# A change to a kernel

A Trainium2 kernel in raw Bass. Each change is traced through the code before it is run; then its result is given, and at the end why.

## The inputs

From the reference program:

~~~python
kernel_name = 'mk_flamingo_gated_d4_seqx_r8_7a48c4'
~~~

The reference program's inputs, by name, type and shape:

~~~text
x: float32 [8, 128, 128]
ctx_1024: float32 [8, 77, 128]
mask_Bx1xS2_ik0: int32 [8, 1, 77]
mask_Bx1xSxS2_ik1: int32 [8, 1, 128, 77]
g_xattn: float32 [4]
g_ffn: float32 [4]
L0_xattn_Wu: float32 [128, 32]
L0_xattn_Wv: float32 [128, 32]
L0_ffn_gate_w: float32 [8, 128]
L0_ffn_wg: float32 [8, 128, 176]
L0_ffn_wu: float32 [8, 128, 176]
L0_ffn_wd: float32 [8, 176, 128]
L0_ffn_swg: float32 [128, 352]
L0_ffn_swu: float32 [128, 352]
L0_ffn_swd: float32 [352, 128]
L1_xattn_Wq: float32 [128, 128]
L1_xattn_bq: float32 [128]
L1_ffn_ln_g: float32 [128]
L1_ffn_ln_b: float32 [128]
L1_ffn_router_w: float32 [128, 8]
L1_ffn_up_W: float32 [8, 128, 512]
L1_ffn_up_b: float32 [8, 512]
L1_ffn_down_W: float32 [8, 512, 128]
L1_ffn_down_b: float32 [8, 128]
L1_ffn_spec0_W: float32 [2, 512, 512]
L1_ffn_spec0_b: float32 [2, 512]
L1_ffn_ln0_g: float32 [2, 512]
L1_ffn_ln0_b: float32 [2, 512]
L1_ffn_spec1a_W: float32 [2, 512, 256]
L1_ffn_spec1a_b: float32 [2, 256]
L1_ffn_spec1b_W: float32 [2, 256, 512]
L1_ffn_spec1b_b: float32 [2, 512]
L1_ffn_ln1_g: float32 [2, 512]
L1_ffn_ln1_b: float32 [2, 512]
L1_ffn_spec2_W: float32 [2, 512, 512]
L1_ffn_spec2_b: float32 [2, 512]
L2_xattn_W: float32 [128, 256]
L2_xattn_b: float32 [128]
L2_ffn_w_gate: float32 [352, 128]
L2_ffn_w_up: float32 [352, 128]
L2_ffn_w_down: float32 [128, 352]
L3_xattn_Wq: float32 [8, 8]
L3_xattn_Wk: float32 [8, 8]
L3_xattn_Wv: float32 [8, 8]
L3_xattn_Wo: float32 [128, 128]
L3_xattn_bo: float32 [128]
L3_ffn_router_w: float32 [128, 8]
L3_ffn_router_b: float32 [8]
L3_ffn_w1: float32 [8, 128, 512]
L3_ffn_b1: float32 [8, 512]
L3_ffn_w2: float32 [8, 512, 128]
L3_ffn_b2: float32 [8, 128]
~~~

## The kernel

This version passes the check below. Parts that the changes do not touch are left out, as marked.

~~~python
import numpy as np
import concourse.bass as bass
from concourse import mybir
from contextlib import ExitStack
B, S, D = 8, 128, 128
T = B * S
KC = 77
NH, DK = 16, 8
R0 = 32
E = 8
HALF = 512
TH = HALF // S
I0 = 176
# ... lines 14 to 16 left out
QB = 16
EPS = 1e-5
MASKED = -1.0e30
RAWCOLS, WCOLS = 3072, 6144
# ... lines 21 to 26 stand in the diff
    for n in range(max(len(x) + i for i, x in enumerate(lists))):
        for i, x in enumerate(lists):
            if 0 <= n - i < len(x):
                out.append(x[n - i])
    return out
def plan():
    areas = []
    at = dict(raw=0)
    def area(unit, kind, base, cols, rows=128):
        raw = at["raw"] if at["raw"] + cols <= RAWCOLS else 0
        at["raw"] = raw + cols
        areas.append(dict(unit=unit, kind=kind, base=base, cols=cols, rows=rows, raw=raw, n=len(areas)))
# ... lines 39 to 59 left out
        return dict(kind=kind, layer=layer, e=e, h=h, i=i, unit=unit, **more)
    def strips(unit, kinds=None):
        out = []
        for a in areas:
            if a["unit"] == unit and (kinds is None or a["kind"] in kinds):
                n = -(-a["cols"] // HALF)
                for k in range(n):
                    c0, c1 = a["cols"] * k // n, a["cols"] * (k + 1) // n
                    out.append(dict(kind="split", layer=None, unit=unit, area=a, c0=c0, c1=c1, last=k == n - 1))
        return out
    def group(kind, layer, e, h, n, **more):
        return [piece(kind, layer, e, h, i, **more) for i in range(n)]
    route = lambda: [dict(kind="route", part=k) for k in range(5)]
# ... lines 73 to 89 stand in the diff
        g = group("down", layer, e, h, 4, buf=buf)
        turned = [piece("wgt", layer, e, k, 0) for k in range(2)]
        spread = lambda h: [piece("spread", layer, e, h, 0)]
# ... lines 93 to 97 left out
    def with_weighing(order):
        out, seen, due = [], set(), []
        for s in order:
# ... lines 101 to 106 left out
            elif due and s["kind"] in JOBS:
                s = due.pop(0)
                out.append(piece("weigh", s["layer"], s["e"], s["h"], 0))
        return out + [piece("weigh", s["layer"], s["e"], s["h"], 0) for s in due]
# ... lines 111 to 117 stand in the diff
        nxt = up(e + 1, 0) if e + 1 < E else []
        if e + 1 >= E:
            new = []
        elif e % 4 == 2:
            new = strips(E0P + e + 1)
        elif e % 4 == 3:
            new = strips(E0P + e + 1, ("up", "down"))
        else:
            new = strips(E0P + e + 1)
        if e % 4 == 2 and e + 2 < E:
            new = new + strips(E0P + e + 2, ("inner",))
        q = []
# ... lines 130 to 136 stand in the diff
            o += weave(spec("turn", 1, 4, buf=3, hi="act"), down(e, 0), nxt[:2])
            o += weave(nxt[2:], down(e, 1))
        elif e % 4 == 1:
# ... lines 140 to 153 left out
    for n in range(len(x) + 2):
# ... lines 155 to 158 left out
        more = strips(E0P + E + n // 2 + 2) if n % 2 == 0 and n // 2 + 2 < E else []
# ... lines 160 to 162 left out
    for layer in (1, 3):
        order[layer] = with_weighing(order[layer])
# ... lines 165 to 167 left out
    for layer in (0, 1, 3):
# ... lines 169 to 216 left out
def program(nc, a, out):
# ... lines 218 to 220 left out
    BEFORE, ORDER, READERS, SLOT_FREE, AREAS = plan()
    NRING = len(RING)
    LAST0, LAST1, LAST3 = ORDER[0][-1], ORDER[1][-1], ORDER[3][-1]
    def group(ring, g):
        return ring[:, (g % 3) * GH * KC:(g % 3 + 1) * GH * KC]
    def area_source(r):
        u, kind = r["unit"], r["kind"]
# ... lines 228 to 235 left out
        layer, e = (1, u - E0P) if u < E0P + E else (3, u - E0P - E)
# ... lines 237 to 255 left out
    with ctx:
# ... lines 257 to 260 left out
        X = sb("X", [128, B, D])
        XN = sb("XN", [128, B, D])
        XT = sb("XT", [128, T])
# ... lines 264 to 267 left out
        CT = sb("CT", [128, B * KC])
# ... lines 269 to 280 left out
        G = sb("G", [128, 4, HALF])
        turned_at = nc.sbuf_base
        SN = sb("SN", [128, 2, 4 * HALF])
        XM = nc.alloc_sbuf_tensor_at("XM", [128, B, D], fp32, offset=turned_at + 4 * 2 * NH * KC)
# ... lines 285 to 287 left out
        BDK = nc.alloc_sbuf_tensor_at("BDK", [128, 2, NH * KC], fp32, offset=turned_at)
        HID = [(H1h[:, 0, :], H1l[:, 0, :]), (H1h[:, 1, :], H1l[:, 1, :]),
               (H2h[:, 0, :], H2l[:, 0, :]), (H2h[:, 1, :], H2l[:, 1, :])]
# ... lines 291 to 305 stand in the diff
        QC = ATT[:, 1024:2048]
        QD = ATT[:, 2048:3072]
        XQ = ATT2[:, 0:T]
# ... lines 309 to 311 left out
        ident = sb("ident", [128, 128])
# ... lines 313 to 322 left out
        WQ1 = sb("WQ1", [128, D])
        BQ1 = sb("BQ1", [128, 1])
        LNG = sb("LNG", [128, 2])
# ... lines 326 to 364 left out
        QS = sb("QS", [128, 2, 64])
        PS = [ctx.enter_context(nc.psum_tensor(f"PS{i}", [128, HALF], fp32)) for i in range(8)]
        in_x, in_ctx, in_first, in_small = sem("in_x"), sem("in_ctx"), sem("in_first"), sem("in_small")
# ... lines 368 to 374 left out
        var_ready, rstd_ready, xn_ready = sem("var_ready"), sem("rstd_ready"), sem("xn_ready")
        xnt_full, xt_ready = sem("xnt_full"), sem("xt_ready")
        xth_ready, xtl_ready = sem("xth_ready"), sem("xtl_ready")
# ... lines 378 to 381 left out
        q_full, q_ready = sem("q_full"), sem("q_ready")
# ... lines 383 to 386 left out
        pt_full, pt_act, pt_dve, o_full, o_done = sem("pt_full"), sem("pt_act"), sem("pt_dve"), sem("o_full"), sem("o_done")
# ... lines 388 to 393 left out
        y0_full, y0_copied, y_turned = sem("y0_full"), sem("y0_copied"), sem("y_turned")
# ... lines 395 to 397 left out
        split_done, down_full, down_free = sem("split_done"), sem("down_full"), sem("down_free")
# ... lines 399 to 405 left out
        def copied_out(g):
            return (pt_dve, g // NG + 1) if g % NG == NG - 1 else (pt_act, (NG - 1) * (g // NG) + g % NG + 1)
# ... lines 408 to 418 left out
        def weights(r, c0, c1, rows=None):
# ... lines 420 to 427 left out
        SMALL = [
# ... lines 429 to 449 left out
        SMALL_IN = 16 * len(SMALL)
# ... lines 451 to 484 left out
        def _(pool):
# ... lines 486 to 506 left out
            def rstd(*steps):
                for k in steps:
                    h = NORM_HALF[k]
                    c = slice(TH * h, TH * h + TH)
                    pool.wait_ge(var_ready, k + 1)
                    g.tensor_tensor(RSTD[:, c], VE[:, c], MHALF[:, c], ALU.pow).then_inc(rstd_ready, 1)
# ... lines 513 to 516 left out
                g.tensor_tensor(lo, RAW[0:r["rows"], r["raw"] + s["c0"]:r["raw"] + s["c1"]], hi.bitcast(fp32),
                                ALU.subtract).then_inc(lo_done, 1)
# ... lines 519 to 533 left out
            def prepare(layer):
                for s in BEFORE[layer]:
                    low_part(s)
            def head_keys(layer, kt, some):
                first = 0 if layer == 1 else B
                for b in some:
                    b += first
                    if b >= 2:
                        pool.wait_ge(s_full, NG * (b - 1))
                    keys = kt[:, (b - first) * KC:(b - first + 1) * KC].rearrange("p (o k) -> p o k", o=1)
                    heads = HM[:, :].rearrange("p (h o) -> p h o", o=1)
                    g.tensor_tensor(BDK[:, b % 2, :].rearrange("p (h k) -> p h k", h=NH),
                                    keys.to_broadcast([128, NH, KC]), heads.to_broadcast([128, NH, KC]),
                                    ALU.mult).then_inc(bdk_ready, 1)
# ... lines 548 to 555 left out
            step(g.memset(V1[:, :, :], 1.0))
            g.tensor_copy(V1[:, :, :].rearrange("k b (h d) -> k b h d", h=NH)[:, :, :, 0:DK],
                          CTX[:, :, :].rearrange("k b (h d) -> k b h d", h=NH)).then_inc(v1_ready, 1)
# ... lines 559 to 568 stand in the diff
            mixture(1)
            rstd(10, 11)
            prepare(3)
# ... lines 572 to 579 left out
        def _(act):
            s = nc.scalar
            for dst, src in FIRST:
# ... lines 583 to 609 stand in the diff
                    if kind == "wgt":
                        act.wait_ge(ring_full, j + 1)
                        copy(WGT[:, h * HALF:(h + 1) * HALF], bank[0:96, :]).then_inc(act_freed, 1)
                    elif kind == "spread":
# ... lines 614 to 617 left out
                        copy(WB[:, (d % 2) * HALF:(d % 2 + 1) * HALF], bank[:, :]).then_inc(act_freed, 1)
                    elif kind == "gate_up":
# ... lines 620 to 623 left out
                        s.activation(G[:, k % 4, 0:2 * I0], bank[:, 0:2 * I0], ACT.Silu).then_inc(act_freed, 1)
                    elif kind == "turn0":
                        act.wait_ge(ring_full, j + 1)
                        rows = 128 if i < 2 else 2 * I0 - 256
                        copy(HID[s_["buf"]][0][0:rows, i * HALF:(i + 1) * HALF], bank[0:rows, :]).then_inc(act_high, 1)
                    else:
# ... lines 630 to 633 left out
                        scale = 1.0
                        if layer == 3:
                            func, bias = ACT.Relu, FB3[:, 4 * e + i:4 * e + i + 1]
                        elif kind == "up":
                            func, bias = ACT.Gelu, UB1[:, 4 * e + i:4 * e + i + 1]
                        elif kind == "spec1a":
                            func, bias = ACT.Gelu, SB1[:, 2 * (e // 4) + i:2 * (e // 4) + i + 1]
                        elif kind == "spec2":
                            func, bias = ACT.Gelu, SB1[:, 4 + 4 * (e // 4) + i:5 + 4 * (e // 4) + i]
                        else:
                            at = 8 * (e % 4) + 4 * (e // 4) + i
                            func = ACT.Gelu if e % 4 == 0 else ACT.Identity
                            scale, bias = LG1[:, at:at + 1], LB1[:, at:at + 1]
                        last = s.activation(G[:, k % 4, :], bank[:, :], func, bias=bias, scale=scale)
                        if s_["hi"] == "act":
                            last = s.activation(HID[s_["buf"]][0][:, i * HALF:(i + 1) * HALF], bank[:, :], func,
                                                bias=bias, scale=scale)
                        last.then_inc(act_freed, 1)
            def attention(first, scale):
                g0 = first * NG
                for i in range(B * NG + EVAC_LAG):
# ... lines 655 to 661 stand in the diff
                        if i >= 3:
                            act.wait_ge(pt_full, g - 2)
# ... lines 664 to 669 stand in the diff
            for i in range(2):
                act.wait_ge(ctxt_full, i + 1)
                copy(CT[:, i * 4 * KC:(i + 1) * 4 * KC], PS[4 + i][:, 0:4 * KC]).then_inc(ct_ready, 1)
            act.wait_ge(in_first, 16 * len(FIRST))
            s.activation(TG[:, :], GB[:, :], ACT.Tanh).then_inc(tg_ready, 1)
            for i in range(2):
                act.wait_ge(a0_up, i + 1)
                copy(VP0[:, i * 4 * KC:(i + 1) * 4 * KC], PS[2 + i][0:R0, 0:4 * KC]).then_inc(a0_upc, 1)
            turned(0)
            for i in range(2):
                act.wait_ge(a0_up, i + 3)
                copy(U0T[:, i * HALF:(i + 1) * HALF], PS[i][0:R0, :]).then_inc(a0_upc, 1)
            for i in range(2):
                act.wait_ge(a0_sub, i + 1)
                c = slice(i * 4 * KC, (i + 1) * 4 * KC)
                s.activation(PB[:, c], SUB[:, c], ACT.Exp, scale=float(R0) ** -0.5).then_inc(a0_exp, 1)
            for i in range(2):
                act.wait_ge(a0_pt, i + 1)
                copy(PT[:, i * HALF:(i + 1) * HALF], PS[6 + i][0:KC, :]).then_inc(a0_ptc, 1)
            def gate(n):
                act.wait_ge(dif_ready, n + 1)
# ... lines 691 to 706 stand in the diff
                copy(K3T[:, i * 4 * KC:(i + 1) * 4 * KC], PS[2 + i][:, 0:4 * KC]).then_inc(k3_ready, 1)
            for i in range(2):
                act.wait_ge(v3_full, i + 1)
# ... lines 710 to 730 left out
            for p in range(B // 2):
                if p + 1 < B // 2:
                    silu(p + 1)
                for t in (2 * p, 2 * p + 1):
                    m = 3 * S * (t % 2)
                    act.wait_ge(f2_t, t + 1)
                    copy(HQT[:, m:m + 2 * S], PS[4 + t % 2][:, 0:2 * S])
                    copy(HQT[0:I2 - 256, m + 2 * S:m + 3 * S], PS[4 + t % 2][0:I2 - 256, 2 * S:3 * S]).then_inc(f2_tc, 1)
# ... lines 739 to 745 stand in the diff
            mixture(2, 3)
        @block.vector
        def _(dve):
# ... lines 749 to 755 left out
            def now(ins):
                step(ins)
                settle()
            def tg(i):
                return TG[:, i:i + 1]
            def moments(h, src):
                for t in range(TH * h, TH * h + TH):
                    step(v.bn_stats(ST[:, t, :], src[:, t, :]))
            def variances(n, h):
                settle()
                for t in range(TH * h, TH * h + TH):
                    step(v.bn_aggr(MV[:, t, :], ST[:, t, :]))
                settle()
                c = slice(TH * h, TH * h + TH)
                v.tensor_scalar(VE[:, c], MV[:, c, 1], EPS, None, ALU.add).then_inc(var_ready, 1)
            def stats(n, h, src):
                moments(h, src)
                variances(n, h)
            def scaled(n, h, src, dst):
                dve.wait_ge(rstd_ready, NORM_STEP[n, h] + 1)
                for t in range(TH * h, TH * h + TH):
                    v.tensor_scalar(dst[:, t, :], src[:, t, :], MV[:, t, 0:1], RSTD[:, t:t + 1],
                                    ALU.subtract, ALU.mult).then_inc(xn_ready, 1)
            def norm(n, src, dst, arrive=None):
                for h in range(2):
                    if arrive:
                        arrive(h)
                    stats(n, h, src)
                for h in range(2):
                    scaled(n, h, src, dst)
            def low_of_xt(n, halves=range(2)):
                for h in halves:
                    dve.wait_ge(xth_ready, 2 * n + h + 1)
                    c = slice(h * HALF, (h + 1) * HALF)
                    v.tensor_tensor(XTl[:, c], XT[:, c], XTh[:, c].bitcast(fp32), ALU.subtract).then_inc(xtl_ready, 1)
            def high_part(s):
                r = s["area"]
                if s["strip"] == r["first"]:
                    dve.wait_ge(loaded[r["n"]], 16 * len(area_loads(r)))
                    if r["after_unit"] is not None:
                        unit_used(dve, r["after_unit"])
                hi, _ = weights(r, s["c0"], s["c1"])
                v.tensor_copy(hi, RAW[0:r["rows"], r["raw"] + s["c0"]:r["raw"] + s["c1"]]).then_inc(hi_done, 1)
            def prepare(layer):
                for s in BEFORE[layer]:
                    high_part(s)
# ... lines 802 to 853 left out
            def mixture(n, layer):
# ... lines 855 to 887 left out
                for s in ORDER[layer]:
                    kind, i, j = s["kind"], s.get("i"), s["job"]
                    h, e = s.get("h"), s.get("e")
                    ready, late = late, []
# ... lines 892 to 899 left out
                    elif kind == "gate_up":
                        bank = ring_bank(layer, j + 1)
# ... lines 902 to 905 left out
                        if e == 0:
                            parts = [(0, 2 * I0, tg(4))]
                        else:
                            x = t * E + 2 * e - 2
# ... lines 910 to 916 stand in the diff
                        bank = ring_bank(layer, j)
                        rows = 128 if i < 2 else 2 * I0 - 256
                        hi, lo = (m[0:rows, i * HALF:(i + 1) * HALF] for m in HID[s["buf"]])
                        dve.wait_ge(act_high, s["hid"])
                        v.tensor_tensor(lo, bank[0:rows, :], hi.bitcast(fp32), ALU.subtract).then_inc(split_done, 1)
                    elif kind in ("up", "spec1a", "spec2", "turn"):
                        hi, lo = (m[:, i * HALF:(i + 1) * HALF] for m in HID[s["buf"]])
                        full = G[:, s["g"] % 4, :]
# ... lines 925 to 927 left out
                        v.tensor_tensor(lo, full, hi.bitcast(fp32), ALU.subtract).then_inc(split_done, 1)
                    elif kind in ("spec0", "spec1b"):
                        tile_stats(s)
                        late = [s]
                        if i == TH - 1:
                            for m in ready:
                                tile_scale(m)
# ... lines 935 to 944 stand in the diff
                    now(v.tensor_tensor(stream(h), PS[6 + h][:, :], stream(h), ALU.add))
                return arrive
            def gated(full, bank, gain):
                def arrive(h):
                    dve.wait_ge(full, h + 1)
                    now(v.scalar_tensor_tensor(stream(h), PS[bank + h][:, :], gain, stream(h), ALU.mult, ALU.add))
                return arrive
            def stream_plus_norm(h):
                xn = XN[:, TH * h:TH * h + TH, :].rearrange("p b d -> p (b d)")
                return v.scalar_tensor_tensor(stream(h), xn, tg(5), stream(h), ALU.mult, ALU.add)
            def first_half_normed(i):
# ... lines 956 to 961 left out
                elif i == 6:
                    dve.wait_ge(xn_ready, TH * (NORM_STEP[3, 0] + 1))
# ... lines 964 to 970 left out
            def attention(first, layer):
                g0 = first * NG
                def bank(g):
                    return PS[g % 3][:, 0:GH * KC].rearrange("p (h k) -> p h k", h=GH)
                def peak(g):
                    dve.wait_ge(s_full, g + 1)
                    v.tensor_reduce(MX[:, (g % 4) * GH:(g % 4 + 1) * GH], bank(g), AX.X, ALU.max).then_inc(max_done, 1)
                def below(g):
# ... lines 979 to 981 left out
                    top = MX[:, (g % 4) * GH:(g % 4 + 1) * GH].rearrange("p (h o) -> p h o", o=1)
                    v.tensor_tensor(group(SUB, g).rearrange("p (h k) -> p h k", h=GH), bank(g),
# ... lines 984 to 990 stand in the diff
                    now(v.reciprocal(RC[:, :], o[:, :, DK]))
                    t = b - first
# ... lines 993 to 999 left out
                    v.tensor_tensor(dst.rearrange("p (h d) -> p h d", h=NH), o[:, :, 0:DK],
                                    rc[:, :].rearrange("p (h o) -> p h o", o=1).to_broadcast([128, NH, DK]),
                                    ALU.mult).then_inc(o_done, 1)
                    if layer == 1:
                        dve.wait_ge(o_done, b + 1)
                        step(v.tensor_tensor(X[:, t, :], X[:, t, :], TMP, ALU.add))
                for i in range(B * NG + WEIGH_LAG):
# ... lines 1007 to 1014 left out
                    g = g0 + i - WEIGH_LAG + 1
                    if g >= g0 and g % NG == NG - 1:
                        weighted(g // NG)
# ... lines 1018 to 1023 stand in the diff
                nb = n // QB
                p = slice(0, parts)
# ... lines 1026 to 1036 left out
            def scaled_back(dst, n, parts=128, scratch=None):
# ... lines 1038 to 1041 left out
                scale = QS[p, 0, 0:nb].rearrange("p (b o) -> p b o", o=1).to_broadcast([parts, nb, QB])
# ... lines 1043 to 1086 left out
            def weighted_values(h):
                dve.wait_ge(a0_o, h + 1)
                for t in range(TH):
                    b = TH * h + t
                    step(v.scalar_tensor_tensor(X[:, b, :], PS[h][:, t * D:(t + 1) * D], RC[:, b:b + 1], X[:, b, :],
                                                ALU.mult, ALU.add))
                settle()
# ... lines 1094 to 1109 stand in the diff
                                       WQK[:, m * DK:(m + 1) * DK].rearrange("p (o e) -> p o e", o=1).to_broadcast([128, NH, DK]),
                                       HM[:, :].rearrange("p (h o) -> p h o", o=1).to_broadcast([128, NH, DK]), ALU.mult)
# ... lines 1112 to 1121 left out
            for h in range(2):
                dve.wait_ge(xn_ready, 6 * B + TH * (h + 1))
# ... lines 1124 to 1155 left out
            for h in range(2):
                dve.wait_ge(y_turned, 4 + h + 1)
                v.tensor_tensor(stream(h), PS[6 + h][:, :], stream(h), ALU.add).then_inc(x_done, 1)
        @block.tensor
        def _(pe):
            t_ = nc.tensor
            def mm(o, l, r, start=True, stop=True):
                return t_.matmul(o, l, r, start=start, stop=stop)
            def mm3(o, l, r, start, stop):
                mm(o, l[0], r[0], start, False)
                mm(o, l[0], r[1], False, False)
                return mm(o, l[1], r[0], False, stop)
# ... lines 1168 to 1180 stand in the diff
                for t in range(B):
                    if t % TH == 0:
                        pe.wait_ge(xt_ready, 2 * k + t // TH + 1)
                    last = mm(PS[4][:, t * E:(t + 1) * E], XT[:, t * S:(t + 1) * S], w)
                last.then_inc(logit_full, 1)
            def mixture(n, layer, first_xtl):
                start = ORDER[layer][0]["job"]
                def ring(j):
# ... lines 1189 to 1203 stand in the diff
                    x = (XTh[:, h * HALF:(h + 1) * HALF], XTl[:, h * HALF:(h + 1) * HALF])
                    def cols(pair, c0, n, p=128):
                        return tuple(m[0:p, c0:c0 + n] for m in pair)
                    def use(kind):
                        r = area_of(u, kind)
                        if i == 0:
                            pe.wait_ge(lo_done, r["ready"])
                        return r
                    if kind == "gate_up":
                        if i == 0:
                            pe.wait_ge(xtl_ready, first_xtl + h + 1)
                        xt = cols(x, i * S, S)
                        for m, name in enumerate(("gate", "up")):
                            w = weights(use(name), 0, 2 * I0)
                            mm3(ring(j + m)[:, 0:2 * I0], xt, w, True, True).then_inc(ring_full, 1)
                    elif kind == "turn0":
                        rows = 128 if i < 2 else 2 * I0 - 256
                        if i == 0:
                            pe.wait_ge(dve_freed, max(m["dve"] for m in ORDER[0] if m["kind"] == "gate_up"
                                                      and m["e"] == e and m["h"] == h))
# ... lines 1224 to 1230 stand in the diff
                            use("down")
                            use("down_rest")
                        pe.wait_ge(split_done, hidden_ready(u, h, ("turn0",), i))
                        rows = 128 if i < 2 else 2 * I0 - 256
                        w = weights(area_of(u, "down"), i * D, (i + 1) * D) if i < 2 else weights(area_of(u, "down_rest"), 0, D)
                        first, last = e == 0 and i == 0, e == E0P - 1 and i == 2
                        ins = mm3(PS[4 + h][:, :], w, cols(HID[s["buf"]], i * HALF, HALF, rows), first, last)
                        if last:
                            ins.then_inc(y0_full, 1)
                    elif kind == "up":
                        w = weights(use("up"), i * 128, (i + 1) * 128)
                        pe.wait_ge(xtl_ready, first_xtl + h + 1)
                        mm3(ring(j)[:, :], w, x, True, True).then_inc(ring_full, 1)
                    elif kind in ("spec1a", "spec2"):
                        width = F2 if kind == "spec1a" else F1
                        r = use("inner")
                        o = ring(j)
                        for f in range(4):
                            if i == 0:
                                pe.wait_ge(split_done, hidden_ready(u, h, ("up",), f))
                            at = f * width + i * 128
# ... lines 1252 to 1291 left out
                    elif kind == "down":
                        r = use("down")
                        d = s["down"] if i == 3 else s["down"] + 1
                        kinds = ("up",) if layer == 3 or e % 4 == 3 else ("spec2", "turn")
                        pe.wait_ge(split_done, hidden_ready(u, h, kinds, i))
# ... lines 1297 to 1301 left out
                        last = mm3(PS[4 + d % 2][:, :], weights(r, i * D, (i + 1) * D), cols(HID[s["buf"]], i * HALF, HALF),
                                   i == 0, i == 3)
                        if i == 3:
# ... lines 1305 to 1313 stand in the diff
                        last.then_inc(y_turned, 1)
            def attention(first, mb):
                g0 = first * NG
                def scores(g):
                    b, t = g // NG, g // NG - first
                    if g % NG == 0:
                        pe.wait_ge(bdk_ready, b + 1)
                    if g - g0 >= 3:
# ... lines 1322 to 1336 stand in the diff
                    b, t = g // NG, g // NG - first
                    pe.wait_ge(*copied_out(g))
                    if g % NG == 0 and t >= 2:
                        pe.wait_ge(o_done, b - 1)
                    for m in range(GH):
                        h = (g % NG) * GH + m
                        c = slice(h * (DK + 1), (h + 1) * (DK + 1))
                        at = (g % 3) * HALF + m * S
                        last = mm(PS[6 + b % 2][:, c], PT[:, at:at + S], V1[:, t, c])
# ... lines 1346 to 1351 stand in the diff
                        keep_clock(3)
                    if g0 <= g0 + i - TURN_LAG < g0 + B * NG:
                        transposes(g0 + i - TURN_LAG)
                    if i >= VALUE_LAG:
                        values(g0 + i - VALUE_LAG)
                    if first and i == B * NG + 1:
                        pe.wait_ge(sub_done, g0 + B * NG - 2)
                        heads_turned(0, PS[2])
                    if i >= B * NG + 2:
                        pe.wait_ge(sub_done, g0 + B * NG)
# ... lines 1362 to 1367 stand in the diff
                    b = TH * h + t
                    last = t_.transpose(bank[:, t * S:(t + 1) * S], ON[:, b * D:(b + 1) * D], ident[:, :])
# ... lines 1370 to 1388 left out
            for i in range(2):
                pe.wait_ge(ct_ready, i + 1)
                mm(PS[2 + i][0:R0, 0:4 * KC], Wv[:, :], CT[:, i * 4 * KC:(i + 1) * 4 * KC]).then_inc(a0_up, 1)
            turn(0, *normed(0, XN))
            for i in range(2):
                pe.wait_ge(xt_ready, i + 1)
                mm(PS[i][0:R0, :], Wu[:, :], XT[:, i * HALF:(i + 1) * HALF]).then_inc(a0_up, 1)
# ... lines 1396 to 1409 left out
                    last.then_inc(a0_o, 1)
            keep_clock(8)
# ... lines 1412 to 1430 stand in the diff
            pe.wait_ge(bd3_ready, 1)
            for i in range(2):
                mm(PS[2 + i][:, 0:4 * KC], BD3[:, 1, :], CT[:, i * 4 * KC:(i + 1) * 4 * KC]).then_inc(k3_full, 1)
# ... lines 1434 to 1477 left out
            for p in range(B // 2):
                if p + 1 < B // 2:
                    up2(p + 1)
                if p == 0:
                    pe.wait_ge(xt_ready, 12)
# ... lines 1483 to 1489 left out
                for t in (2 * p, 2 * p + 1):
                    pe.wait_ge(f2_tc, t + 1)
                    for c in range(3):
                        k = min(128, I2 - 128 * c)
                        at = 3 * S * (t % 2) + c * S
# ... lines 1495 to 1498 left out
            turn(6, *normed(7, XN))
            for i in range(2):
# ... lines 1501 to 1507 stand in the diff
            keep_clock(8)
            turn(7, *normed(8, XN), halves=(0,))
# ... lines 1510 to 1512 left out
GH = 4
NG = NH // GH
NORM_STEP = {(n, h): 2 * n + h for n in range(9) for h in range(2)}
# ... lines 1516 to 1558 left out
~~~

## The check

Each version is built for the chip and then run in the instruction-level simulator with its race detector on. The run must end, and the outputs must be finite and agree with the reference within bounds. A version can fail by a data race, a semaphore race, a deadlock, NaN or inf, wrong values, a read of memory that it has not written, or a refusal by the build. The simulator fills memory that was never written with NaN and refuses most reads of bytes that still belong to an earlier tile.

## Change 1, to the kernel above

~~~diff
--- before.py
+++ after.py
@@ -21,6 +21,8 @@
 E0P = 5
 U0COLS = 4 * I0 + 3 * D
 RING = (0, 1, 2, 3, 6, 7)
+HELD = ("y_copy", "y_back", "y_sum", "y_stats", "y_scale", "x_turn", "x_copy", "q_up", "q_copy",
+        "late_scale", "late_stats", "late_norm")
 JOBS = ("up", "spec0", "spec1a", "spec1b", "spec2", "turn", "wgt", "spread")
 def weave(*lists):
     out = []
@@ -73,17 +75,29 @@
     second = [dict(kind="second")]
     order = {0: [], 1: [], 3: []}
     before = {0: strips(0), 1: strips(E0P), 3: strips(E0P + E) + strips(E0P + E + 1)}
-    x = [(p, h) for p in range(E0P) for h in range(2)]
+    x = [(0, 0), (0, 1)] + [(p, h) for h in range(2) for p in range(1, E0P)]
+    chain = lambda *kinds: [dict(kind=k) for k in kinds]
     for n in range(len(x) + 2):
-        a = group("gate_up", 0, *x[n], TH) if n < len(x) else []
-        b = group("turn0", 0, *x[n - 1], 3, buf=(n - 1) % 4) if 1 <= n <= len(x) else []
+        a = group("gate_up", 0, *x[n], TH, slot=n % 2) if n < len(x) else []
+        b = group("turn0", 0, *x[n - 1], 3, buf=(n - 1) % 4, slot=(n - 1) % 2) if 1 <= n <= len(x) else []
         c = group("down0", 0, *x[n - 2], 3, buf=(n - 2) % 4) if n >= 2 else []
-        more = strips(n // 2 + 1) if n % 2 == 0 and n // 2 + 1 < E0P else []
+        more = strips(n + 1) if n + 1 < E0P else []
         if n == 0:
             k = route()
             order[0] += k[0:1] + a[0:2] + k[1:2] + a[2:3] + k[2:3] + a[3:4] + k[3:4] + more
         elif n == 1:
-            order[0] += a[0:1] + k[4:5] + weave(a[1:], b, c)
+            order[0] += a[0:1] + k[4:5] + weave(a[1:], b, c, more)
+        elif n == E0P + 2:
+            order[0] += weave(a, b, c) + chain("y_copy")
+        elif n == E0P + 3:
+            u = weave(a, b, c)
+            order[0] += u[:3] + chain("y_back") + u[3:6] + chain("y_sum") + u[6:8] + chain("y_stats") + u[8:]
+        elif n == E0P + 4:
+            u = weave(a, b, c)
+            order[0] += u[:4] + chain("y_scale") + u[4:8] + chain("x_turn", "x_copy") + u[8:]
+        elif n == E0P + 5:
+            u = weave(a, b, c)
+            order[0] += u[:2] + chain("q_up", "q_copy") + u[2:]
         else:
             order[0] += weave(a, b, c, more)
     def down_of(layer, e, h, buf):
@@ -111,7 +125,8 @@
     up = lambda e, h: group("up", 1, e, h, 4, buf=h + (2 if e % 4 == 3 else 0), hi="act")
     down = lambda e, h: down_of(1, e, h, h + 2)
     o = order[1]
-    o += up(0, 0) + second
+    u, s = up(0, 0), group("spec0", 1, 0, 0, TH)
+    o += u[0:1] + chain("late_scale") + u[1:2] + chain("late_stats") + u[2:4] + chain("late_norm") + s[0:2] + second
     wq = [dict(kind="quantise", layer=1, i=i) for i in range(7)]
     for e in range(E):
         spec = lambda kind, h, n, **m: group(kind, 1, e, h, n, **m)
@@ -130,7 +145,7 @@
         if e in (2, 6):
             q, wq = wq[:4], wq[4:]
         if e % 4 == 0:
-            o += weave(spec("spec0", 0, TH), up(e, 1), new[:4])
+            o += weave(s[2:] if e == 0 else spec("spec0", 0, TH), up(e, 1), new[:4])
             k = route() if e == 0 else []
             o += k[0:1]
             o += weave(spec("spec0", 1, TH), spec("turn", 0, 4, buf=2, hi="act"), new[4:], k[1:])
@@ -291,15 +306,15 @@
         ATT = over("ATT", 0, [128, 8 * HALF])
         ATT3 = over("ATT3", 1, [128, 8 * HALF])
         ATT2 = over("ATT2", 2, [128, 8 * HALF])
-        QT = ATT[:, 0:T]
-        SUB = ATT[:, 1024:1024 + NH * KC]
-        PB = ATT[:, 2304:2304 + NH * KC]
+        QT = [ATT[:, 3 * HALF:4 * HALF], ATT[:, 7 * HALF:8 * HALF]]
+        SUB = ATT[:, 0:NH * KC]
+        PB = ATT[:, 4 * HALF:4 * HALF + NH * KC]
         PT = ATT2[0:KC, 0:NH * S]
         ON = ATT2[:, 2048:3072]
         TMP = ATT3[:, 0:D]
         ONT = ATT3[:, 1024:2048]
         K3T = ATT3[:, 2048:2048 + B * KC]
-        U0T = ATT[0:R0, 0:T]
+        U0T = ATT2[0:R0, 2048:2048 + T]
         VP0 = ATT3[0:R0, 0:B * KC]
         CSB = ATT2[:, 0:T]
         QA = ATT[:, 0:T]
@@ -559,10 +574,13 @@
             rstd(2, 3)
             mixture(0)
             pool.wait_ge(ct_ready, 2)
-            rstd(4, 5)
+            rstd(4)
+            pool.wait_ge(split_done, LAST0["hid"])
             head_keys(1, CT, range(2))
+            rstd(5)
+            head_keys(1, CT, range(2, TH + 1))
             prepare(1)
-            head_keys(1, CT, range(2, B - 1))
+            head_keys(1, CT, range(TH + 1, B - 1))
             rstd(6)
             head_keys(1, CT, range(B - 1, B))
             rstd(7, 8, 9)
@@ -583,27 +601,41 @@
                 act.dma_start(dst, src).then_inc(in_first, 16)
             def copy(o, i):
                 return s.activation(o, i, ACT.Copy)
-            def turned(k, split=False, affine=False, halves=range(2)):
+            def turned(k, split=False, affine=False, halves=range(2), bank=None):
                 for h in halves:
+                    full = PS[6 + h] if bank is None else bank
                     act.wait_ge(xnt_full, 2 * k + h + 1)
                     c = slice(h * HALF, (h + 1) * HALF)
                     for d, ready in ((XT[:, c], xt_ready), (XTh[:, c], xth_ready))[0:1 + split]:
                         if affine:
-                            last = s.activation(d, PS[6 + h][:, :], ACT.Identity, scale=LNG[:, 0:1], bias=LNG[:, 1:2])
+                            last = s.activation(d, full[:, :], ACT.Identity, scale=LNG[:, 0:1], bias=LNG[:, 1:2])
                         else:
-                            last = copy(d, PS[6 + h][:, :])
+                            last = copy(d, full[:, :])
                         last.then_inc(ready, 1)
+            def y0_out(h):
+                act.wait_ge(y0_full, h + 1)
+                copy(XT[:, h * HALF:(h + 1) * HALF], PS[4 + h][:, :]).then_inc(y0_copied, 1)
+            def queries(h, bank):
+                act.wait_ge(in_small, SMALL_IN)
+                act.wait_ge(q_full, h + 1)
+                s.activation(QT[h], bank[:, :], ACT.Identity, bias=BQ1[:, 0:1]).then_inc(q_ready, 1)
             def mixture(n, layer):
                 for s_ in ORDER[layer]:
                     kind = s_["kind"]
-                    if kind in ("split", "quantise", "down", "down0", "spec0", "spec1b", "weigh"):
+                    if kind in ("split", "quantise", "down", "down0", "spec0", "spec1b", "weigh") or kind in HELD:
+                        if kind == "y_copy":
+                            y0_out(0)
+                        elif kind == "x_copy":
+                            turned(2, halves=(0,), bank=PS[4])
+                        elif kind == "q_copy":
+                            queries(0, PS[4])
                         continue
                     if kind == "route":
                         if s_["part"] == 0:
                             gate(n)
                         continue
                     if kind == "second":
-                        turned(3 if layer == 1 else 7, split=True, affine=layer == 1, halves=(1,))
+                        turned(3 if layer == 1 else 7, split=True, affine=layer == 1, halves=(1,), bank=PS[5])
                         continue
                     e, h, i, j = s_["e"], s_["h"], s_["i"], s_["job"]
                     bank = ring_bank(layer, j)
@@ -655,7 +687,7 @@
                     g = g0 + i - EVAC_LAG
                     if g >= g0 and g % NG != NG - 1:
                         act.wait_ge(pt_full, g + 1)
-                        copy(PT[:, (g % 3) * HALF:(g % 3 + 1) * HALF], PS[3 + g % 3][0:KC, :]).then_inc(pt_act, 1)
+                        copy(PT[:, (g % 3) * HALF:(g % 3 + 1) * HALF], PS[3 + g % 2][0:KC, :]).then_inc(pt_act, 1)
                     g = g0 + i
                     if i < B * NG:
                         act.wait_ge(sub_done, g + 1)
@@ -664,6 +696,12 @@
                         s.activation(group(PB, g), group(SUB, g), ACT.Exp, scale=scale).then_inc(exp_done, 1)
                     if first and i == B * NG + 1:
                         heads_turned(0, PS[2])
+                    if not first and i == 8:
+                        turned(2, halves=(1,), bank=PS[5])
+                    if not first and i == 10:
+                        queries(1, PS[5])
+                    if not first and i == B * NG + 1:
+                        turned(3, split=True, affine=True, halves=(0,), bank=PS[5])
             def heads_turned(h, bank):
                 act.wait_ge(ont_full, h + 1)
                 copy(ONT[:, h * HALF:(h + 1) * HALF], bank[:, :]).then_inc(ont_ready, 1)
@@ -691,16 +729,8 @@
                 s.activation(RT[:, 1, :], RT[:, 0, :], ACT.Exp).then_inc(gate_exp, 1)
             turned(1, split=True)
             mixture(0, 0)
-            for i in range(2):
-                act.wait_ge(y0_full, i + 1)
-                copy(XT[:, i * HALF:(i + 1) * HALF], PS[4 + i][:, :]).then_inc(y0_copied, 1)
-            turned(2)
-            act.wait_ge(in_small, SMALL_IN)
-            for i in range(2):
-                act.wait_ge(q_full, i + 1)
-                s.activation(QT[:, i * HALF:(i + 1) * HALF], PS[i][:, :], ACT.Identity, bias=BQ1[:, 0:1]).then_inc(q_ready, 1)
+            y0_out(1)
             attention(0, float(DK) ** -0.5)
-            turned(3, split=True, affine=True, halves=(0,))
             mixture(1, 1)
             for i in range(2):
                 act.wait_ge(k3_full, i + 1)
@@ -739,7 +769,7 @@
             turned(6)
             for i in range(2):
                 act.wait_ge(q_full, i + 3)
-                copy(QT[:, i * HALF:(i + 1) * HALF], PS[i][:, :]).then_inc(q_ready, 1)
+                copy(QT[i], PS[i][:, :]).then_inc(q_ready, 1)
             attention(B, float(D) ** -0.5)
             heads_turned(1, PS[0])
             turned(7, split=True, halves=(0,))
@@ -910,7 +940,7 @@
                             parts = [(m * I0, I0, WG[:, x + m:x + m + 1]) for m in range(2)]
                         for at, width, w in parts:
                             c = slice(at, at + width)
-                            last = v.scalar_tensor_tensor(SN[:, h, i * 2 * I0 + at:i * 2 * I0 + at + width],
+                            last = v.scalar_tensor_tensor(SN[:, s["slot"], i * 2 * I0 + at:i * 2 * I0 + at + width],
                                                           bank[:, c], w, G[:, k % 4, c], ALU.mult, ALU.mult)
                         last.then_inc(dve_freed, 1)
                     elif kind == "turn0":
@@ -935,10 +965,38 @@
                             ready, late = [s], []
                     elif kind == "weigh":
                         weigh(s)
+                    elif kind == "y_sum":
+                        y0_summed(0, PS[4])
+                    elif kind == "y_stats":
+                        stats(2, 0, X)
+                    elif kind == "y_scale":
+                        scaled(2, 0, X, XN)
+                    elif kind == "late_scale":
+                        scaled(3, 1, X, XN)
+                    elif kind == "late_stats":
+                        dve.wait_ge(xn_ready, TH * (NORM_STEP[3, 1] + 1))
+                        stats(4, 1, XN)
+                    elif kind == "late_norm":
+                        scaled(4, 1, XN, XM)
+                        now(stream_plus_norm(1))
                     for m in ready:
                         tile_scale(m)
             def stream(h):
                 return X[:, TH * h:TH * h + TH, :].rearrange("p b d -> p (b d)")
+            def y0_summed(h, bank):
+                dve.wait_ge(y_turned, h + 1)
+                now(v.tensor_tensor(stream(h), bank[:, :], stream(h), ALU.add))
+            def second_half_normed(i):
+                if i == 2:
+                    y0_summed(1, PS[5])
+                elif i == 3:
+                    moments(1, X)
+                elif i == 4:
+                    variances(2, 1)
+                elif i == 6:
+                    scaled(2, 1, X, XN)
+                elif 10 <= i < 10 + len(BEFORE[1]):
+                    high_part(BEFORE[1][i - 10])
             def summed(n):
                 def arrive(h):
                     dve.wait_ge(y_turned, 2 * n + h + 1)
@@ -984,7 +1042,7 @@
                                     top.to_broadcast([128, GH, KC]), ALU.subtract).then_inc(sub_done, 1)
                 def evacuate(g):
                     dve.wait_ge(pt_full, g + 1)
-                    v.tensor_copy(PT[:, (g % 3) * HALF:(g % 3 + 1) * HALF], PS[3 + g % 3][0:KC, :]).then_inc(pt_dve, 1)
+                    v.tensor_copy(PT[:, (g % 3) * HALF:(g % 3 + 1) * HALF], PS[3 + g % 2][0:KC, :]).then_inc(pt_dve, 1)
                 def weighted(b):
                     dve.wait_ge(o_full, b + 1)
                     o = PS[6 + b % 2][:, 0:NH * (DK + 1)].rearrange("p (h d) -> p h d", h=NH)
@@ -1018,6 +1076,7 @@
                         if layer == 1 and g // NG - first < 4:
                             bias_row(g // NG - first)
                     if layer == 1:
+                        second_half_normed(i)
                         first_half_normed(i - (TH * NG + WEIGH_LAG - 2))
                 settle()
             def quantise(src, n, parts=128, scratch=None):
@@ -1094,16 +1153,9 @@
             norm(1, X, XN, weighted_values)
             low_of_xt(0)
             mixture(0, 0)
-            norm(2, X, XN, summed(0))
-            prepare(1)
             attention(0, 1)
+            low_of_xt(1, (0,))
             stats(3, 1, X)
-            low_of_xt(1, (0,))
-            scaled(3, 1, X, XN)
-            dve.wait_ge(xn_ready, TH * (NORM_STEP[3, 1] + 1))
-            stats(4, 1, XN)
-            scaled(4, 1, XN, XM)
-            now(stream_plus_norm(1))
             mixture(1, 1)
             for m in range(3):
                 last = v.tensor_tensor(BD3[:, m, :].rearrange("p (h e) -> p h e", h=NH),
@@ -1168,13 +1220,24 @@
             def keep_clock(n, bank=PS[5]):
                 for _ in range(n):
                     mm(bank[:, :], identb[:, :], MB1[:, 0:HALF])
-            def turn(k, src, ready, halves=range(2)):
+            def turn(k, src, ready, halves=range(2), bank=None):
                 for h in halves:
+                    full = PS[6 + h] if bank is None else bank
                     for t in range(TH):
                         i = TH * h + t
                         ready(i)
-                        last = t_.transpose(PS[6 + h][:, t * S:(t + 1) * S], src(i), ident[:, :])
+                        last = t_.transpose(full[:, t * S:(t + 1) * S], src(i), ident[:, :])
                     last.then_inc(xnt_full, 1)
+            def y0_back(h, bank):
+                pe.wait_ge(y0_copied, h + 1)
+                for t in range(TH):
+                    at = h * HALF + t * S
+                    last = t_.transpose(bank[:, t * D:(t + 1) * D], XT[:, at:at + S], ident[:, :])
+                last.then_inc(y_turned, 1)
+            def queries(h, bank):
+                pe.wait_ge(in_small, SMALL_IN)
+                pe.wait_ge(xt_ready, 4 + h + 1)
+                mm(bank[:, :], WQ1[:, :], XT[:, h * HALF:(h + 1) * HALF]).then_inc(q_full, 1)
             def normed(n, buf):
                 return lambda i: buf[:, i, :], lambda i: pe.wait_ge(xn_ready, TH * NORM_STEP[n, i // TH] + i % TH + 1)
             def logits(n, w, k):
@@ -1189,15 +1252,24 @@
                     if j >= start + NRING:
                         pe.wait_ge(*reader(j - NRING))
                     elif RING[j - start] >= 6:
-                        pe.wait_ge(xth_ready, first_xtl + RING[j - start] - 5)
+                        if layer == 0:
+                            pe.wait_ge(xth_ready, first_xtl + RING[j - start] - 5)
+                        else:
+                            pe.wait_ge(o_done, (B if layer == 1 else 2 * B) + RING[j - start] - 7)
                     return ring_bank(layer, j)
                 for s in ORDER[layer]:
                     kind = s["kind"]
-                    if kind in ("split", "quantise", "route", "weigh"):
+                    if kind in ("split", "quantise", "route", "weigh") or kind in HELD:
+                        if kind == "y_back":
+                            y0_back(0, PS[4])
+                        elif kind == "x_turn":
+                            turn(2, *normed(2, XN), halves=(0,), bank=PS[4])
+                        elif kind == "q_up":
+                            queries(0, PS[4])
                         continue
                     if kind == "second":
                         k, src, w = (3, normed(4, XM), RW1) if layer == 1 else (7, normed(8, XN), RW3)
-                        turn(k, *src, halves=(1,))
+                        turn(k, *src, halves=(1,), bank=PS[5])
                         logits(n, w[:, :], k)
                         continue
                     e, h, i, j, u = s["e"], s["h"], s["i"], s["job"], s["unit"]
@@ -1224,7 +1296,7 @@
                         o = ring(j)
                         for t in range(TH):
                             at = t * 2 * I0 + i * 128
-                            last = t_.transpose(o[0:rows, t * S:(t + 1) * S], SN[:, h, at:at + rows], ident[:, :])
+                            last = t_.transpose(o[0:rows, t * S:(t + 1) * S], SN[:, s["slot"], at:at + rows], ident[:, :])
                         last.then_inc(ring_full, 1)
                     elif kind == "down0":
                         if i == 0:
@@ -1305,9 +1377,7 @@
                             last.then_inc(down_full, 1)
             def turn_back(n):
                 for b in range(B):
-                    if n == 0:
-                        pe.wait_ge(y0_copied, b // TH + 1)
-                    elif b % TH == 0:
+                    if b % TH == 0:
                         pe.wait_ge(y_added, (LAST1 if n == 1 else LAST3)["add"] - 1 + b // TH)
                     last = t_.transpose(PS[6 + b // TH][:, (b % TH) * D:(b % TH + 1) * D], XT[:, b * S:(b + 1) * S], ident[:, :])
                     if b % TH == TH - 1:
@@ -1322,15 +1392,17 @@
                         pe.wait_ge(sub_done, g - 2)
                     o = PS[g % 3][:, 0:GH * KC]
                     c = (g % NG) * GH * KC
-                    mm(o, QT[:, t * S:(t + 1) * S], BDK[:, b % 2, c:c + GH * KC], True, False)
+                    if g % NG == 0 and t % TH == 0:
+                        pe.wait_ge(q_ready, 2 * (first > 0) + t // TH + 1)
+                    mm(o, QT[t // TH][:, (t % TH) * S:(t % TH + 1) * S], BDK[:, b % 2, c:c + GH * KC], True, False)
                     mask = mb[:, t * KC:(t + 1) * KC].rearrange("p (o k) -> p o k", o=1).to_broadcast([128, GH, KC])
                     mm(o.rearrange("p (h k) -> p h k", h=GH), identb[:, :], mask, False, True).then_inc(s_full, 1)
                 def transposes(g):
                     pe.wait_ge(exp_done, g + 1)
-                    if g - g0 >= 3:
-                        pe.wait_ge(*copied_out(g - 3))
+                    if g - g0 >= 2:
+                        pe.wait_ge(*copied_out(g - 2))
                     for m in range(GH):
-                        last = t_.transpose(PS[3 + g % 3][0:KC, m * S:(m + 1) * S],
+                        last = t_.transpose(PS[3 + g % 2][0:KC, m * S:(m + 1) * S],
                                             group(PB, g)[:, m * KC:(m + 1) * KC], ident[:, :])
                     last.then_inc(pt_full, 1)
                 def values(g):
@@ -1346,6 +1418,8 @@
                     if g % NG == NG - 1:
                         last.then_inc(o_full, 1)
                 for i in range(B * NG + VALUE_LAG):
+                    if not first:
+                        second_half(i)
                     if i < B * NG:
                         scores(g0 + i)
                     if i < TURN_LAG:
@@ -1362,6 +1436,15 @@
                         keep_clock(2, PS[1])
                 if first:
                     projected(0)
+            def second_half(i):
+                if i == 1:
+                    y0_back(1, PS[5])
+                elif i == 9:
+                    turn(2, *normed(2, XN), halves=(1,), bank=PS[5])
+                elif i == 12:
+                    queries(1, PS[5])
+                elif i == B * NG + 2:
+                    turn(3, *normed(4, XM), halves=(0,), bank=PS[5])
             def heads_turned(h, bank):
                 pe.wait_ge(o_done, B + TH * (h + 1))
                 for t in range(TH):
@@ -1412,19 +1495,8 @@
             turn(1, *normed(1, XN))
             logits(0, GW0[:, :], 1)
             mixture(0, 0, 0)
-            pe.wait_ge(split_done, LAST0["hid"])
-            turn_back(0)
-            keep_clock(16)
-            turn(2, *normed(2, XN))
-            pe.wait_ge(in_small, SMALL_IN)
-            for i in range(2):
-                pe.wait_ge(xt_ready, 4 + i + 1)
-                mm(PS[i][:, :], WQ1[:, :], XT[:, i * HALF:(i + 1) * HALF]).then_inc(q_full, 1)
             pe.wait_ge(v1_ready, 1)
-            pe.wait_ge(q_ready, 2)
             attention(0, MB1)
-            pe.wait_ge(o_done, B - 1)
-            turn(3, *normed(4, XM), halves=(0,))
             mixture(1, 1, 2)
             pe.wait_ge(act_freed, LAST1["act"])
             turn_back(1)
@@ -1501,7 +1573,6 @@
                 pe.wait_ge(xt_ready, 12 + i + 1)
                 mm(PS[i][:, :], BD3[:, 0, :], XT[:, i * HALF:(i + 1) * HALF]).then_inc(q_full, 1)
             pe.wait_ge(v3_ready, 2)
-            pe.wait_ge(q_ready, 4)
             attention(B, MB3)
             heads_turned(1, PS[0])
             projected(1)
~~~

### Trace

1. The diff, hunk by hunk.
   - `HELD` names the new order entries.
   - The layer 0 order becomes (0,0),(0,1),(1..4,0),(1..4,1), with `slot=n%2` and `strips(n + 1)`. Chains for half 0 go in at n = 7 to 10.
   - The layer 1 order gets `late_*` entries and two early `spec0` pieces.
   - QT becomes ATT[1536:2048] and ATT[3584:4096]. SUB moves to 0, PB to 2048, U0T to ATT2[2048:3072].
   - Pool: `rstd(4)`, a wait on `split_done`, then `head_keys`, with `rstd(5)` between them.
   - ACT: `turned` takes a bank. `y0_out`, `queries` and HELD dispatch are new. Attention evacuates PS[3 + g % 2] and handles half 1 through PS[5].
   - DVE: `SN[:, s["slot"]]`, HELD work and `second_half_normed`. The old norm(2), prepare(1) and late norms leave the tail.
   - PE: `y0_back`, `queries`, ring waits on `o_done`, `transposes` in two banks and `second_half(i)`. The block after mixture 0 goes, with its waits on `split_done`, on `y0_copied` (in `turn_back(0)`) and on `q_ready` 2.

2. Layer 0 order and SN. n = 4 is (3,0) in slot 0 and n = 6 is (1,1) in slot 0. Could gate_up at n = 6 overwrite SN before PE has transposed it? Before it starts n = 6, DVE has processed every `turn0` of x[4] (emitted at n = 5), each behind `dve.wait_ge(act_high, s["hid"])`. ACT sets that after `ring_full` of the transpose, so the reads of slot 0 are over.

3. Unit weights. Unit 1 is split at n = 0 and used from n = 2. Unit 4 is split at n = 3 and used at n = 5. All five units must stay resident until n = 11: 5 × 1088 = 5440 columns, under WCOLS = 6144. The bases are in left-out lines, so this stays open but fits by size.

4. The half 0 chain through PS[4]. The last down0 of (4,0) is at n = 7 and gives `y0_full` 1. `y_copy` reads PS[4] and gives `y0_copied` 1, on which `y0_back(0)` waits before it writes PS[4]. DVE `y_sum` waits `y_turned` 1. `y_stats` raises `var_ready` to 5. Pool `rstd(4)` follows mixture(0), whose last strip is at n = 3, and gives `rstd_ready` 5. `y_scale` then feeds `x_turn`, `xnt_full` 5, `xt_ready` 5 and `q_up`. No later down0 touches PS[4], since h = 1 goes to PS[5]. Each wait names an earlier producer, and no cycle appears.

5. QT[0] is written at n = 10 while HID is live. `turn0` fills columns i*512 for i < 3, thus 0:1536 of each buffer. If ATT lies over H1h, as its size and place suggest, 1536:2048 and 3584:4096 are spare. SUB ends at 1232 and PB at 3280, both clear of QT. U0T lies beside PT (columns up to 2048), and ON is not written in layer 0's printed lines. This holds.

6. BDK overlays SN. Pool waits `split_done` for `LAST0["hid"]` before `head_keys(1, CT, range(2))`, so all `turn0` reads are done. `rstd(5)` waits `var_ready` 6, given by DVE at i = 4. PE needs `bdk_ready` 3 only at i = 8. DVE at i = 6 waits `rstd_ready` 6, which comes in time. No deadlock.

7. The half 1 path uses PS[5]. Writers and readers of PS[5] after the last down0 of (4,1), in PE order:
   - last down0 of h = 1: writes PS[5], `y0_full` reaches 2;
   - `pe.wait_ge(v1_ready, 1)`, then `attention(0, MB1)`;
   - i = 0: `second_half(0)` does nothing; `scores(0)` writes PS[0]; then `if i < TURN_LAG:` runs `keep_clock(3)`;
   - i = 1: `y0_back(1, PS[5])` waits `y0_copied` 2.

   ACT, after mixture 0, runs `y0_out(1)`: it waits `y0_full` 2 and reads all of PS[5] into XT[:, 512:1024].

8. What does `keep_clock(3)` write? The definition is `def keep_clock(n, bank=PS[5])`, and each trip is `mm(bank[:, :], identb[:, :], MB1[:, 0:HALF])` with start=True. So at i = 0 PE overwrites all 128 partitions × 512 columns of PS[5]. Formerly this came after `turn_back(0)`, whose `y0_copied` waits ordered it behind the ACT copy; that block is removed.

9. Does something else order the i = 0 writes behind ACT's read? `v1_ready` is a Pool event from setup. `bdk_ready` 1 needs Pool, and Pool needs `split_done` of the last turn0, by DVE, before the last down0 even finishes. `q_ready` 1 comes from `q_copy` at n = 10, which on ACT's queue precedes `y0_out(1)`. The first `s_full` banks have no further wait at g < 3. None of these follows `y0_copied` 2. PE needs only two short matmuls between the `y0_full` increment and its first clock matmul, while ACT has just begun a 512-column read. The Trainium skill's PSUM page says a TensorE write and a ScalarE access to one bank and quadrant at once collide, and the hardware does not arbitrate. The question stays unanswered by any wait.

10. A second place of the same kind. If TURN_LAG is 2 or more, `keep_clock(3)` also runs at i = 1 after `y0_back(1, PS[5])`, with no wait for DVE, which reads PS[5] at its i = 2. TURN_LAG is in a left-out line, but the i = 0 case needs only TURN_LAG ≥ 1, which the lag between scores and transposes requires: `transposes(g)` waits `exp_done` for a group whose scores were issued.

11. Remaining places. `transposes` waits `copied_out(g - 2)` with two banks, which matches g % 2. QT[1] is awaited by `q_ready` 2 at t = 4 (i = 16), while `queries(1)` is at PE i = 12 and ACT i = 10. The `second` turn uses PS[5], whose earlier tenant (turn 3, half 0) is drained before `xtl_ready` lets the layer 1 ups run. The ring waits on `o_done` for banks 6 and 7 cover the last two reads of the value banks.

12. Weighing. Steps 2, 4, 6 and 11 show consistent counts; the weight bases in step 3 are unseen. The fault in steps 7 to 9 lies on every schedule: no edge connects ACT's read of PS[5] with the clock matmuls. It would also spoil values, but the race should be reported first. The forecast is a data race on PSUM bank 5.

Verdict before the run: it fails with a data race (chance of passing: 10 in 100).

### Result

The version failed with a data race.

~~~text
PsumBankConflict: PSUM bank conflict (core 0): PE WRITE(PS5) and the earlier Activation READ(PS5) both use PSUM bank 5, partitions 0-31, and nothing orders them: the earlier instruction is Activation instruction #97 and engine PE is only synchronized with Activation instructions through #96.
Prior Instruction I-841 : ACT Activation wait:S[y0_full]>=2 out=[dt.float32@XT_set+512:[[1024, 128], [1, 512]]] in=[dt.float32@PS5_set:[[512, 128], [1, 512]], 0, 1, 0] func=ActivationFunctionType.Copy  update:S[y0_copied]++1
Current Instruction I-5290 :  PE Matmult out=[dt.float32@PS5_set:[[512, 128], [1, 512]]] in=[dt.bfloat16@MB1_set:[[616, 128], [1, 512]], dt.bfloat16@identb_set:[[128, 128], [1, 128]]] start_tensor_calc=True stop_tensor_calc=True tile_size=(128, 128) tile_position=(0, 0) 
~~~

## Trying a fix

Steps 7 to 10: Activation instruction #97, I-841, is `y0_out(1)` reading PS5. PE I-5290 is a clock matmul of `keep_clock(3)`. The clock needs another bank in the first attention; PS[4] is drained once `scores(0)` has waited for `q_ready` 1.

~~~diff
--- before.py
+++ after.py
@@ -1424,5 +1424,5 @@
                         scores(g0 + i)
                     if i < TURN_LAG:
-                        keep_clock(3)
+                        keep_clock(3, PS[5] if first else PS[4])
                     if g0 <= g0 + i - TURN_LAG < g0 + B * NG:
                         transposes(g0 + i - TURN_LAG)
~~~

Before PS[4] is overwritten, PE has waited for `q_ready` 1, which follows the last ACT read; DVE's read precedes `x_turn` through `xn_ready`. The probability transposes enter PS[4] later on PE itself. PS[5] then carries only the half 1 chain, including DVE's sum of step 10. The later attention keeps PS[5]. The main risk is a second fault hidden so far: unseen lags could deadlock ACT's last `turned`, or an overlay may race. Chance of passing: 77 in 100.

The patched version failed with a data race.

~~~text
PsumBankConflict: PSUM bank conflict (core 0): Activation READ(PS1) and the earlier PE WRITE(PS1) both use PSUM bank 1, partitions 0-31, and nothing orders them: the earlier instruction is PE instruction #2214 and engine Activation is only synchronized with PE instructions through #2202. Two engines may not access one 2048-byte PSUM bank within the same 32-partition quadrant at the same time, reads included and whether or not their bytes overlap (here partitions 0-127 on PE and 0-127 on Activation): the bank is one single-ported RAM per partition and the hardware does not arbitrate. On trn2 the NEFF runs to completion and NRT reports TRAINIUM_NC_ERROR_TYPE_PSUM_COLLISION (NRT_EXEC_COMPLETED_WITH_ERR, code 1004), a colliding read can return corrupted data and a colliding Activation or DVE write is mostly dropped; measured for every pairing of a PE write, an Activation read or write and a DVE read or write in one block, clean across quadrants and across banks. Order the two with a semaphore wait, or put them on different banks. (neuron-cc's scheduler fences such pairs, in a pass concou
~~~

### A second try, on top of the first

The run shows no PS5 conflict: the first fault is gone, and another that it hid now shows. The message, cut at its end, has Activation reading PS1, synchronized with PE only through #2202, after PE #2214 wrote it. It names no source line; the likely pair is in the later attention. There PE projects `BD3[:, 0, :]` into PS[0] and PS[1], and ACT copies each to `QT[i]`, raising `q_ready` to 3 and 4. Change 1 deleted `pe.wait_ge(q_ready, 4)`. Now `scores` waits for 3 at t = 0 and for 4 only at t = 4, yet the second score group already writes PS[1]. The first attention is safe: its queries use PS[4] and PS[5]. PE needs count 4 before the later attention.

~~~diff
--- before.py
+++ after.py
@@ -1574,4 +1574,5 @@
                 mm(PS[i][:, :], BD3[:, 0, :], XT[:, i * HALF:(i + 1) * HALF]).then_inc(q_full, 1)
             pe.wait_ge(v3_ready, 2)
+            pe.wait_ge(q_ready, 4)
             attention(B, MB3)
             heads_turned(1, PS[0])
~~~

Count 4 follows ACT's read of PS[1], so both projection banks are drained before any score group or clock matmul of the later attention. ACT makes both copies ahead of its own `attention(B, ...)` and they need only `q_full` 3 and 4, so the wait adds no cycle. The remaining risk lies in the last mixture, where ring banks 6 and 7 now wait on `o_done` and the second turn uses PS[5]. Chance of passing: 85 in 100.

The patched version passed the check.

The run confirms that both patches together pass in the simulator; no chip ran them. They cure both conflicts. The restored wait also holds back the first two score groups, giving up the overlap with ACT's second query copy, and makes the `q_ready` waits in `scores` redundant there. "The second score group already writes PS[1]" is false: g0 is 32, so the third does. "Only the half 1 chain" omits `turn(3, ...)` of half 0, also through PS[5].

## Why change 1 failed

The deciding rule is the Trainium skill's PSUM page: a TensorE write and a ScalarE access in one bank and quadrant at the same time collide, and the hardware does not arbitrate. In the passing kernel `turn_back(0)` waited for `y0_copied` 2 before any attention clock matmul. After the change the first wait for that count is in `second_half(1)`, one trip too late.

The same rule decides the second fault. In layer 3 `scores` writes PS[2], PS[0], then PS[1]. `q_ready` 3 covers the copy out of PS[0], not the one out of PS[1]. The third group runs ahead of that copy only if TURN_LAG is 2 or more; at 1, `transposes` has already waited for an ACT exp that follows both copies. The second message names no source line, so this pair is inferred. Its numbers fit: from #2202, the second projection, to #2214 are twelve PE instructions, as many as two trips of two score matmuls and three clock matmuls and then the two score matmuls of the third group. The deleted `pe.wait_ge(q_ready, 4)` had protected the bank as well as the queries.

A chip would be harmed too, whenever the accesses overlap.

The trace in hindsight. The forecast was right, and steps 7 to 9 decided it. Step 3 overstates one thing: not all five units must stay until n = 11. Unit 0's last use is the down0 of (0,1) at n = 3, and unit 1's is at n = 8; the 5440 columns are only an upper bound, so the conclusion on size is unharmed. Step 10 leaned on the left-out TURN_LAG for its second place, and on a lag argument for the first, which does not hold: with a lag of 0, `scores` would still come before `transposes` in the same trip. The result settles that `keep_clock` runs that early. The patched version clears both places with PS[4] in the first attention. One omission: step 1 lists the removed `q_ready` 2 but not the removed `pe.wait_ge(q_ready, 4)`, and step 11 checks QT[1] only in layer 1. So the PS[1] hazard in layer 3 was missed, and the first try's run exposed it. Step 3's weight bases and step 5's overlay placement rested on left-out lines; the patched version keeps both and passed.

To carry over. When a block of waits is removed or moved later, list every PSUM bank the following matmuls write, including a helper's default bank such as `bank=PS[5]`, and find for each bank that ScalarE or VectorE accessed before a wait, direct or through a chain, that follows their last access to it. A wait on a value may also have been guarding the bank it was copied from.
